# A change to a kernel

A Trainium2 kernel in raw Bass. Each change is traced through the code before it is run; then its result is given, and at the end why.

## The kernel

This version passes the check below.

~~~python
from contextlib import ExitStack
from types import SimpleNamespace
import concourse.bass as bass
from concourse import mybir
ALU = mybir.AluOpType
ACT = mybir.ActivationFunctionType
AX = mybir.AxisListType
F32 = mybir.dt.float32
F32R = mybir.dt.float32r
BF16 = mybir.dt.bfloat16
U32 = mybir.dt.uint32
P = 128
EPS = 1e-5
NEG = -1e30
def wait(eng, sem, value):
    if not (isinstance(value, int) and value <= 0):
        eng.wait_ge(sem, value)
def build(nc, x, noise, ln1_w, ln1_b, ln2_w, ln2_b, Wq, Wk, Wv, Wo, bo, Wr, br, Wn, bn, Wsk, bsk,
          W1, b1, W2, b2, out):
    B, T, C = x.shape
    H, _, HS = Wq.shape
    E, _, HF = W1.shape
    K = 2
    N = B * T
    J = 4
    G = J * P
    NG = N // G
    NB = P // T
    CH = HF // P
    MG = K * N // G + E
    ER = N + G
    RW = 132
    LW = 96
    NL = 2 * E + 1
    FAR = 1 << 24
    SCALE = float(C) ** -0.5
    assert C == P and HS == 32 and T == 32 and H * HS == C and NG % 2 == 0 and MG % 2 == 0
    xt = x.rearrange("b t c -> (b t) c").rearrange("(n p) c -> p n c", p=P)
    noise_t = noise.rearrange("b t e -> (b t) e").rearrange("(n p) e -> p n e", p=P)
    out_t = out.rearrange("b t c -> (b t) c").rearrange("(n p) c -> p n c", p=P)
    rows = nc.dram_tensor("expert_rows", [E * ER + E * G, RW], F32, kind="Internal").ap()
    results = nc.dram_tensor("expert_results", [K * N, C], F32, kind="Internal").ap()
    results_t = results.rearrange("(k n p) c -> p k n c", k=K, p=P)
    wsplit = nc.dram_tensor("split_weights", [E * P, 4 * HF], F32, kind="Internal").ap()
    biases = nc.dram_tensor("biases", [E * P, CH + 1], F32, kind="Internal").ap()
    ctx = ExitStack()
    with ctx:
        def sb(name, shape, dt=F32):
            return ctx.enter_context(nc.sbuf_tensor(name, shape, dt))
        def sem(name):
            return ctx.enter_context(nc.semaphore(name))
        ident = sb("ident", [P, P])
        before = sb("before", [P, P], BF16)
        ones = sb("ones", [P, P], BF16)
        zeros = sb("zeros", [P, P])
        causal = sb("causal", [P, T])
        in_batch = sb("in_batch", [P, NB, T])
        expert_no = sb("expert_no", [P, E])
        wq = sb("wq", [C, H, HS])
        wk = sb("wk", [C, H, HS])
        wv = sb("wv", [C, H, HS])
        wo = sb("wo", [C, C])
        wrouter = sb("wrouter", [C, LW])
        brouter = sb("brouter", [P, NL])
        bo_row = sb("bo_row", [P, C])
        norm1 = sb("norm1", [C, 2])
        norm2 = sb("norm2", [C, 2])
        one = sb("one", [P, 1])
        xres = sb("xres", [P, N // P, C])
        noise_sb = sb("noise_sb", [P, N // P, E])
        gates = sb("gates", [P, N // P, K])
        fill = sb("fill", [P, E])
        stats = sb("stats", [P, 2, J, 6])
        moments = sb("moments", [P, 2, J, 2])
        var_eps = sb("var_eps", [P, 2, J])
        log_var = sb("log_var", [P, 2, J])
        rstd0 = sb("rstd0", [P, 2, J])
        newt_a = sb("newt_a", [P, 2, J])
        newt_b = sb("newt_b", [P, 2, J])
        rstd = sb("rstd", [P, 2, J])
        z1 = sb("z1", [P, 2, J, C])
        z2 = sb("z2", [P, 2, J, C])
        hT = sb("hT", [C, G])
        qT = sb("qT", [C, G])
        kT = sb("kT", [C, G])
        v_sb = sb("v_sb", [P, 2, J, C])
        sc = sb("sc", [P, H, J, T])
        sc_m = sb("sc_m", [P, H, J, T])
        smax = sb("smax", [P, H, J])
        probs = sb("probs", [P, H, J, T])
        psum_row = sb("psum_row", [P, H, J])
        prec = sb("prec", [P, H, J])
        pn = sb("pn", [P, H, J, T])
        pT = sb("pT", [P, 2, H, J, T])
        oT = sb("oT", [C, J, NB, T])
        nT = sb("nT", [C, G])
        logit = sb("logit", [P, J, NL])
        nabs = sb("nabs", [P, J, E])
        nexp = sb("nexp", [P, J, E])
        nlog = sb("nlog", [P, J, E])
        spl = sb("spl", [P, J, E])
        nsp = sb("nsp", [P, J, E])
        noisy = sb("noisy", [P, J, E])
        top = sb("top", [P, J, 8])
        top_i = sb("top_i", [P, J, 8], U32)
        top_f = sb("top_f", [P, K, J])
        hot = sb("hot", [P, K, J, E])
        hot_any = sb("hot_any", [P, J, E], BF16)
        gdiff = sb("gdiff", [P, J])
        gexp = sb("gexp", [P, J])
        gden = sb("gden", [P, J])
        gfirst = sb("gfirst", [P, J])
        gsecond = sb("gsecond", [P, J])
        keep = sb("keep", [P, J])
        rowno = sb("rowno", [P, J, E])
        rowhot = sb("rowhot", [P, K * J, E])
        rows_of = sb("rows_of", [P, 2, K * J], U32)
        token = sb("token", [P, K, J])
        pay = sb("pay", [P, 2, K, J, RW])
        blocks_of = sb("blocks_of", [P, E])
        over = sb("over", [P, E, NG])
        steps512 = sb("steps512", [P, NG])
        below = sb("below", [P, E, E])
        ends3 = sb("ends3", [P, E, E])
        ends = sb("ends", [P, E])
        block_no = sb("block_no", [P, MG])
        past = sb("past", [P, MG, E])
        jump = sb("jump", [P, E])
        past_jump = sb("past_jump", [P, MG, E])
        exp_f = sb("exp_f", [P, MG])
        row_f = sb("row_f", [P, MG])
        weights_at = sb("weights_at", [P, MG], U32)
        rows_at = sb("rows_at", [P, MG], U32)
        fill_u = sb("fill_u", [P, E], U32)
        region_no = sb("region_no", [P, E])
        count = sb("count", [P, E])
        row_part = sb("row_part", [P, MG])
        blank = sb("blank", [P, J, RW])
        wraw = sb("wraw", [P, 2 * HF])
        wcut = sb("wcut", [P, 4 * HF], F32R)
        bias_t = sb("bias_t", [P, E, CH + 1])
        wexp = sb("wexp", [P, 2, 4 * HF], F32R)
        bexp = sb("bexp", [P, 2, CH + 1])
        xg = sb("xg", [P, 2, J, RW])
        words = sb("words", [P, 2, J], U32)
        x32 = sb("x32", [C, G])
        xhi = sb("xhi", [C, 2, G], F32R)
        xlo = sb("xlo", [C, 2, G], F32R)
        h32 = sb("h32", [P, 2, G])
        hhi = sb("hhi", [P, CH, G], F32R)
        hlo = sb("hlo", [P, CH, G], F32R)
        yT = sb("yT", [C, G])
        yrow = sb("yrow", [P, 2, J, C])
        yin = pay[:, :, :, :, 0:C]
        half = z1
        fin = z2
        ps = ctx.enter_context(nc.psum_tensor("ps", [P, 8, 512], F32))
        s = SimpleNamespace(**{n: sem(n) for n in (
            "x_in0 x_in1 consts_in biases_in ident_set batch_mask causal_made mask_set pool_consts router_zeroed noise_in "
            "raw_in cut_high cut_low cut_out bias_out blank_set blank_word blank_out pay_zeroed "
            "norm1 norm1_log norm1_r0 norm2 norm2_log norm2_r0 "
            "z1T_made hT_made q_made q_copied k_made k_copied v_made v_copied s_made s_masked s_max s_less exp_made "
            "p_sum p_inv p_norm pT_made o_made oT_made wo_made x1_made bo_added "
            "z2T_made nT_made logits_made route noise_exp noise_log gate_exp rank_made pay_word token_next pay_made "
            "sent0 sent1 "
            "table pads_out "
            "e_in0 e_in1 w_in0 w_in1 words_kept xgT_made x32_made x_hi x_lo h_made h32_made h_hi h_lo y_made yT_made yrow_made yrow_copied "
            "res_out0 res_out1 "
            "f_in0 f_in1 f_half f_made f_out0 f_out1").split()})
        norm_step, norm_log, norm_r0 = [s.norm1, s.norm2], [s.norm1_log, s.norm2_log], [s.norm1_r0, s.norm2_r0]
        x_in, sent, e_in, w_in = ([s.x_in0, s.x_in1], [s.sent0, s.sent1], [s.e_in0, s.e_in1],
                                 [s.w_in0, s.w_in1])
        res_out, f_in, f_out = [s.res_out0, s.res_out1], [s.f_in0, s.f_in1], [s.f_out0, s.f_out1]
        NORM = 7
        ROUTE = 21
        SENT = 16 * K * J
        CONSTS = 16 * 11
        TABLE = 13
        pay_u = pay[:].bitcast(U32)
        blank_u = blank[:].bitcast(U32)
        xg_u = xg[:].bitcast(U32)
        def pair(n, par, per):
            if isinstance(n, int):
                return (n // 2) * per
            return n * (per // 2) - par * (per // 2)
        def tiles(a, n):
            return a[:, bass.ds(n * J, J), :]
        def tile(a, n, j):
            return a[:, bass.ds(n * J + j, 1), :]
        def pipeline(eng, step):
            for t in range(-2, 3):
                step(t, t % 2)
            with eng.Fori(3, NG - 4, 2) as t:
                step(t, 1)
                step(t + 1, 0)
            for t in range(NG - 3, NG + 3):
                step(t, t % 2)
        def apart(eng, *waits):
            known = [(q, v if isinstance(v, int) else eng.to_reg(v)) for q, v in waits]
            if not all(isinstance(v, int) for _, v in known):
                eng.wait_ge(s.pool_consts, 1)
            for q, v in known:
                wait(eng, q, v)
        def live(n):
            return not isinstance(n, int) or 0 <= n < NG
        def upto(n):
            return min(n, NG) if isinstance(n, int) else n
        block = ctx.enter_context(nc.Block())
        @block.sync
        def _(sp):
            def load_x(n, par):
                apart(sp, (s.norm1, (n - 1) * NORM))
                sp.dma_start(tiles(xres, n), xt[:, bass.ds(n * J, J), :]).then_inc(x_in[par], 16)
            load_x(0, 0)
            load_x(1, 1)
            sp.dma_start(norm1[:, 0:1], ln1_w.unsqueeze(1)).then_inc(s.consts_in, 16)
            sp.dma_start(norm1[:, 1:2], ln1_b.unsqueeze(1)).then_inc(s.consts_in, 16)
            sp.dma_start(norm2[:, 0:1], ln2_w.unsqueeze(1)).then_inc(s.consts_in, 16)
            sp.dma_start(norm2[:, 1:2], ln2_b.unsqueeze(1)).then_inc(s.consts_in, 16)
            sp.dma_start(wq[:], Wq.rearrange("h c s -> c h s")).then_inc(s.consts_in, 16)
            sp.dma_start(wk[:], Wk.rearrange("h c s -> c h s")).then_inc(s.consts_in, 16)
            sp.dma_start(wv[:], Wv.rearrange("h c s -> c h s")).then_inc(s.consts_in, 16)
            sp.dma_start(wo[:], Wo).then_inc(s.consts_in, 16)
            sp.wait_ge(s.router_zeroed, 1)
            sp.dma_start(wrouter[:, 0:E], Wr).then_inc(s.consts_in, 16)
            sp.dma_start(wrouter[:, E:2 * E], Wn).then_inc(s.consts_in, 16)
            sp.dma_start(wrouter[:, 2 * E:NL], Wsk).then_inc(s.consts_in, 16)
            sp.dma_start(bo_row[:], bo.partition_broadcast(P)).then_inc(s.biases_in, 16)
            sp.dma_start(brouter[:, 0:E], br.partition_broadcast(P)).then_inc(s.biases_in, 16)
            sp.dma_start(brouter[:, E:2 * E], bn.partition_broadcast(P)).then_inc(s.biases_in, 16)
            sp.dma_start(brouter[:, 2 * E:NL], bsk.partition_broadcast(P)).then_inc(s.biases_in, 16)
            sp.dma_start(noise_sb[:], noise_t).then_inc(s.noise_in, 16)
            with sp.Fori(2, NG - 1, 2) as n:
                load_x(n, 0)
                load_x(n + 1, 1)
            with nc.allow_non_contiguous_dma(reason="a few KB of biases"):
                for e in range(E):
                    sp.dma_start(bias_t[:, e, 0:CH], b1[e].rearrange("(k p) -> p k", p=P)).then_inc(s.biases_in, 16)
                    sp.dma_start(bias_t[:, e, CH:CH + 1], b2[e].unsqueeze(1)).then_inc(s.biases_in, 16)
            sp.wait_ge(s.biases_in, 16 * (4 + 2 * E))
            sp.dma_start(biases.rearrange("(e p) k -> p e k", p=P), bias_t[:]).then_inc(s.bias_out, 16)
            sp.wait_ge(s.blank_word, 1)
            for e in range(E):
                sp.dma_start(rows[E * ER + e * G:E * ER + (e + 1) * G, :].rearrange("(p j) c -> p j c", j=J),
                             blank[:]).then_inc(s.blank_out, 16)
            sp.wait_ge(s.table, TABLE)
            for e in range(E):
                first = sp.value_load(fill_u[0:1, e:e + 1], min_val=0, max_val=E * ER - G)
                sp.dma_start(rows[bass.ds(first, G), :].rearrange("(p j) c -> p j c", j=J),
                             blank[:]).then_inc(s.pads_out, 16)
            sp.wait_ge(s.blank_out, 16 * E)
            sp.wait_ge(s.pads_out, 16 * E)
            sp.wait_ge(s.bias_out, 16)
            sp.wait_ge(s.cut_out, 16 * E)
            for q in sent:
                sp.wait_ge(q, SENT * NG // 2)
            def load_block(i, par):
                row = sp.value_load(rows_at[0:1, bass.ds(i, 1)], min_val=0, max_val=E * ER + (E - 1) * G)
                at = sp.value_load(weights_at[0:1, bass.ds(i, 1)], min_val=0, max_val=(E - 1) * P)
                apart(sp, (s.x32_made, i - 1),
                          (s.words_kept, i - 1))
                sp.dma_start(xg[:, par], rows[bass.ds(row, G), :].rearrange("(p j) c -> p j c", j=J)
                             ).then_inc(e_in[par], 16)
                apart(sp, (s.yT_made, i - 1))
                sp.dma_start(wexp[:, par].bitcast(F32), wsplit[bass.ds(at, P), :]).then_inc(w_in[par], 16)
                sp.dma_start(bexp[:, par], biases[bass.ds(at, P), :]).then_inc(w_in[par], 16)
            load_block(0, 0)
            load_block(1, 1)
            with sp.Fori(2, MG - 1, 2) as i:
                load_block(i, 0)
                load_block(i + 1, 1)
            for q in res_out:
                sp.wait_ge(q, 16 * J * MG // 2)
            def load_results(n, par):
                apart(sp, (s.f_made, n - 1))
                for k in range(K):
                    sp.dma_start(yin[:, par, k], results_t[:, k, bass.ds(n * J, J), :]).then_inc(f_in[par], 16)
            load_results(0, 0)
            load_results(1, 1)
            with sp.Fori(2, NG - 1, 2) as n:
                load_results(n, 0)
                load_results(n + 1, 1)
        @block.tensor
        def _(pe):
            def transposes(to, of, ready):
                for j in range(J):
                    m = nc.tensor.transpose(to[:, j * P:(j + 1) * P], of[:, j], ident[:])
                m.then_inc(ready, 1)
            def step(t, par):
                odd = 1 - par
                n = t
                if live(n):
                    apart(pe, (s.k_copied, n + 1),
                              (s.oT_made, n - 1))
                    for j in range(J):
                        for b in range(NB):
                            for h in range(H):
                                at = slice(j * P + b * T, j * P + (b + 1) * T)
                                m = nc.tensor.matmul(ps[b * T:(b + 1) * T, h, j * T:(j + 1) * T],
                                                     qT[h * HS:(h + 1) * HS, at], kT[h * HS:(h + 1) * HS, at],
                                                     start=True, stop=True,
                                                     tile_position=(h * HS, b * T))
                    m.then_inc(s.s_made, 1)
                n = t + 1
                if live(n):
                    pe.wait_ge(s.norm1, (n + 1) * NORM)
                    wait(pe, s.x1_made, n - 2)
                    transposes(ps[:, 4, :], z1[:, odd], s.z1T_made)
                n = t - 2
                if live(n):
                    pe.wait_ge(s.norm2, (n + 1) * NORM)
                    wait(pe, s.k_copied, upto(n + 3))
                    transposes(ps[:, 6, :], z2[:, par], s.z2T_made)
                n = t + 1
                if live(n):
                    pe.wait_ge(s.hT_made, n + 1)
                    nc.tensor.matmul(ps[:, 4, :], wq[:].rearrange("c h s -> c (h s)"), hT[:],
                                     start=True, stop=True).then_inc(s.q_made, 1)
                    wait(pe, s.nT_made, n - 2)
                    nc.tensor.matmul(ps[:, 6, :], wk[:].rearrange("c h s -> c (h s)"), hT[:],
                                     start=True, stop=True).then_inc(s.k_made, 1)
                n = t - 3
                if live(n):
                    pe.wait_ge(s.route, n * ROUTE + 10)
                    wait(pe, s.route, n * ROUTE)
                    for j in range(J):
                        rank = ps[:, 7, 384 + j * E:384 + (j + 1) * E]
                        nc.tensor.matmul(rank, before[:], hot_any[:, j, :], start=True, stop=(j == 0))
                        for i in range(j):
                            nc.tensor.matmul(rank, ones[:], hot_any[:, i, :], start=False, stop=(i == j - 1))
                    for j in range(J):
                        m = nc.tensor.matmul(ps[:, 7, 416:416 + E], ones[:], hot_any[:, j, :],
                                             start=(j == 0), stop=(j == J - 1))
                    m.then_inc(s.rank_made, 1)
                n = t - 1
                if live(n):
                    apart(pe, (s.pT_made, n + 1),
                              (s.s_masked, upto(n + 2)))
                    for j in range(J):
                        for h in range(H):
                            for b in range(NB):
                                m = nc.tensor.matmul(ps[h * HS:(h + 1) * HS, b, P + j * T:P + (j + 1) * T],
                                                     v_sb[b * T:(b + 1) * T, odd, j, h * HS:(h + 1) * HS],
                                                     pT[b * T:(b + 1) * T, odd, h, j, :], start=True, stop=True,
                                                     tile_position=(b * T, h * HS))
                    m.then_inc(s.o_made, 1)
                n = t + 1
                if live(n):
                    wait(pe, s.v_copied, n)
                    for j in range(J):
                        m = nc.tensor.matmul(ps[:, 5, j * P:(j + 1) * P], hT[:, j * P:(j + 1) * P],
                                             wv[:].rearrange("c h s -> c (h s)"), start=True, stop=True)
                    m.then_inc(s.v_made, 1)
                n = t - 1
                if live(n):
                    pe.wait_ge(s.oT_made, n + 1)
                    wait(pe, s.q_copied, upto(n + 3))
                    for j in range(J):
                        m = nc.tensor.matmul(ps[:, 4, j * P:(j + 1) * P], oT[:, j].rearrange("c b t -> c (b t)"),
                                             wo[:], start=True, stop=True)
                    m.then_inc(s.wo_made, 1)
                n = t - 2
                if live(n):
                    pe.wait_ge(s.nT_made, n + 1)
                    wait(pe, s.route, n * ROUTE)
                    for j in range(J):
                        m = nc.tensor.matmul(ps[:, 7, j * LW:(j + 1) * LW], nT[:, j * P:(j + 1) * P], wrouter[:],
                                             start=True, stop=True)
                    m.then_inc(s.logits_made, 1)
            pe.wait_ge(s.pool_consts, 1)
            pe.wait_ge(s.consts_in, CONSTS)
            pipeline(nc.tensor, step)
            def rows_in(i, par):
                pe.wait_ge(e_in[par], pair(i, par, 16) + 16)
                wait(pe, s.x32_made, i)
                transposes(ps[:, 5, :], xg[:, par, :, 0:C], s.xgT_made)
            def rows_out(i):
                wait(pe, s.yT_made, i + 1)
                wait(pe, s.yrow_copied, i)
                transposes(ps[:, 6, :], yT[:].rearrange("c (j p) -> c j p", j=J), s.yrow_made)
            def experts(i, par, first=False, last=False):
                pe.wait_ge(s.x_lo, i + 1)
                pe.wait_ge(w_in[par], pair(i, par, 32) + 32)
                for c in range(CH):
                    w_hi = wexp[:, par, c * P:(c + 1) * P]
                    w_lo = wexp[:, par, 2 * HF + c * P:2 * HF + (c + 1) * P]
                    wait(pe, s.h32_made, (i - 1) * CH + c + 1)
                    nc.tensor.matmul(ps[:, c, :], w_hi, xhi[:, par], start=True, stop=False)
                    nc.tensor.matmul(ps[:, c, :], w_hi, xlo[:, par], start=False, stop=False)
                    nc.tensor.matmul(ps[:, c, :], w_lo, xhi[:, par], start=False, stop=True).then_inc(s.h_made, 1)
                if not last:
                    rows_in(i + 1, 1 - par)
                if not first:
                    rows_out(i - 1)
                wait(pe, s.yT_made, i)
                for c in range(CH):
                    w_hi = wexp[:, par, HF + c * P:HF + (c + 1) * P]
                    w_lo = wexp[:, par, 3 * HF + c * P:3 * HF + (c + 1) * P]
                    pe.wait_ge(s.h_lo, i * CH + c + 1)
                    nc.tensor.matmul(ps[:, 4, :], w_hi, hhi[:, c], start=(c == 0), stop=False)
                    nc.tensor.matmul(ps[:, 4, :], w_lo, hhi[:, c], start=False, stop=False)
                    m = nc.tensor.matmul(ps[:, 4, :], w_hi, hlo[:, c], start=False, stop=(c == CH - 1))
                m.then_inc(s.y_made, 1)
            pe.wait_ge(s.route, NG * ROUTE)
            pe.wait_ge(s.x1_made, NG)
            pe.wait_ge(s.nT_made, NG)
            rows_in(0, 0)
            experts(0, 0, first=True)
            with nc.tensor.Fori(1, MG - 2, 2) as i:
                experts(i, 1)
                experts(i + 1, 0)
            experts(MG - 1, 1, last=True)
            rows_out(MG - 1)
        @block.scalar
        def _(act):
            def norm_power(w, n):
                act.wait_ge(norm_step[w], n * NORM + 3)
                nc.scalar.activation(log_var[:, w], var_eps[:, w], ACT.Ln).then_inc(norm_log[w], 1)
                act.wait_ge(norm_log[w], n + 1)
                nc.scalar.activation(rstd0[:, w], log_var[:, w], ACT.Exp, scale=-0.5).then_inc(norm_r0[w], 1)
            def step(t, par):
                odd = 1 - par
                n = t + 2
                if live(n):
                    norm_power(0, n)
                n = t - 3
                if live(n):
                    act.wait_ge(s.route, n * ROUTE + 2)
                    nc.scalar.activation(nexp[:], nabs[:], ACT.Exp, scale=-1.0).then_inc(s.noise_exp, 1)
                    act.wait_ge(s.noise_exp, n + 1)
                    nc.scalar.activation(nlog[:], nexp[:], ACT.Ln, bias=one[:]).then_inc(s.noise_log, 1)
                n = t + 1
                if live(n):
                    act.wait_ge(s.z1T_made, n + 1)
                    wait(act, s.v_made, n)
                    nc.scalar.activation(hT[:], ps[:, 4, :], ACT.Identity, bias=norm1[:, 1:2],
                                         scale=norm1[:, 0:1]).then_inc(s.hT_made, 1)
                n = t - 2
                if live(n):
                    act.wait_ge(s.z2T_made, n + 1)
                    wait(act, s.logits_made, n)
                    nc.scalar.activation(nT[:], ps[:, 6, :], ACT.Identity, bias=norm2[:, 1:2],
                                         scale=norm2[:, 0:1]).then_inc(s.nT_made, 1)
                n = t
                if live(n):
                    act.wait_ge(s.s_less, n + 1)
                    wait(act, s.p_norm, n)
                    nc.scalar.activation(probs[:], sc_m[:], ACT.Exp, scale=SCALE).then_inc(s.exp_made, 1)
                n = t - 3
                if live(n):
                    act.wait_ge(s.route, n * ROUTE + 11)
                    nc.scalar.activation(gexp[:], gdiff[:], ACT.Exp).then_inc(s.gate_exp, 1)
                n = t + 1
                if live(n):
                    act.wait_ge(s.q_made, n + 1)
                    wait(act, s.s_made, n)
                    nc.scalar.activation(qT[:], ps[:, 4, :], ACT.Copy).then_inc(s.q_copied, 1)
                    act.wait_ge(s.k_made, n + 1)
                    nc.scalar.activation(kT[:], ps[:, 6, :], ACT.Copy).then_inc(s.k_copied, 1)
                n = t - 1
                if live(n):
                    act.wait_ge(s.o_made, n + 1)
                    wait(act, s.wo_made, n)
                    nc.scalar.activation(oT[:], ps[:, 0:NB, P:2 * P].rearrange("c b (j t) -> c j b t", t=T),
                                         ACT.Copy).then_inc(s.oT_made, 1)
                n = t + 1
                if live(n):
                    act.wait_ge(s.v_made, n + 1)
                    wait(act, s.o_made, n - 1)
                    nc.scalar.activation(v_sb[:, odd].rearrange("p j c -> p (j c)"), ps[:, 5, :],
                                         ACT.Copy).then_inc(s.v_copied, 1)
                n = t - 1
                if live(n):
                    norm_power(1, n)
            act.wait_ge(s.consts_in, CONSTS)
            act.wait_ge(s.pool_consts, 1)
            pipeline(nc.scalar, step)
            def affine_rows(i):
                act.wait_ge(s.xgT_made, i + 1)
                wait(act, s.x_lo, i)
                nc.scalar.activation(x32[:], ps[:, 5, :], ACT.Identity, bias=norm2[:, 1:2],
                                     scale=norm2[:, 0:1]).then_inc(s.x32_made, 1)
            def experts(i, par, last=False):
                for c in range(CH):
                    act.wait_ge(s.h_made, i * CH + c + 1)
                    wait(act, s.h_lo, i * CH + c - 1)
                    nc.scalar.activation(h32[:, c % 2], ps[:, c, :], ACT.Relu,
                                         bias=bexp[:, par, c:c + 1]).then_inc(s.h32_made, 1)
                if not last:
                    affine_rows(i + 1)
                act.wait_ge(s.y_made, i + 1)
                wait(act, s.yrow_made, i)
                nc.scalar.activation(yT[:], ps[:, 4, :], ACT.Identity,
                                     bias=bexp[:, par, CH:CH + 1]).then_inc(s.yT_made, 1)
            affine_rows(0)
            experts(0, 0)
            with nc.scalar.Fori(1, MG - 2, 2) as i:
                experts(i, 1)
                experts(i + 1, 0)
            experts(MG - 1, 1, last=True)
            def store(n, par):
                act.wait_ge(s.f_made, n + 1)
                act.dma_start(out_t[:, bass.ds(n * J, J), :], fin[:, par]).then_inc(f_out[par], 16)
            with nc.scalar.Fori(0, NG - 1, 2) as n:
                store(n, 0)
                store(n + 1, 1)
            for q in f_out:
                act.wait_ge(q, 16 * NG // 2)
        @block.vector
        def _(dve):
            ev = nc.vector
            def norm_stats(w, n):
                for j in range(J):
                    m = ev.bn_stats(stats[:, w, j:j + 1], tile(xres, n, j))
                m.then_inc(norm_step[w], 1)
                apart(dve, (norm_step[w], n * NORM + 1))
                for j in range(J):
                    m = ev.bn_aggr(moments[:, w, j], stats[:, w, j])
                m.then_inc(norm_step[w], 1)
                dve.wait_ge(norm_step[w], n * NORM + 2)
                ev.tensor_scalar(var_eps[:, w], moments[:, w, :, 1], EPS, None, ALU.add).then_inc(norm_step[w], 1)
            def norm_rows(w, n, z):
                dve.wait_ge(norm_r0[w], n + 1)
                ev.tensor_tensor(newt_a[:, w], rstd0[:, w], rstd0[:, w], ALU.mult).then_inc(norm_step[w], 1)
                dve.wait_ge(norm_step[w], n * NORM + 4)
                ev.scalar_tensor_tensor(newt_b[:, w], newt_a[:, w], -0.5, var_eps[:, w], ALU.mult,
                                        ALU.mult).then_inc(norm_step[w], 1)
                dve.wait_ge(norm_step[w], n * NORM + 5)
                ev.scalar_tensor_tensor(rstd[:, w], newt_b[:, w], 1.5, rstd0[:, w], ALU.add,
                                        ALU.mult).then_inc(norm_step[w], 1)
                dve.wait_ge(norm_step[w], n * NORM + 6)
                for j in range(J):
                    m = ev.tensor_scalar(z[:, j:j + 1], tile(xres, n, j), moments[:, w, j, 0:1], rstd[:, w, j:j + 1],
                                         ALU.subtract, ALU.mult)
                m.then_inc(norm_step[w], 1)
            def step(t, par):
                odd = 1 - par
                n = t + 2
                if live(n):
                    apart(dve, (x_in[par], pair(n, par, 16) + 16))
                    norm_stats(0, n)
                n = t - 3
                if live(n):
                    dve.wait_ge(s.logits_made, n + 1)
                    ev.tensor_tensor(logit[:], ps[:, 7, 0:J * LW].rearrange("p (j l) -> p j l", j=J)[:, :, 0:NL],
                                     brouter[:].unsqueeze(1).to_broadcast([P, J, NL]), ALU.add).then_inc(s.route, 1)
                    dve.wait_ge(s.route, n * ROUTE + 1)
                    zn = logit[:, :, E:2 * E]
                    ev.scalar_tensor_tensor(nabs[:], zn, -1.0, zn, ALU.mult, ALU.max).then_inc(s.route, 1)
                n = t + 2
                if live(n):
                    wait(dve, s.z1T_made, n - 1)
                    norm_rows(0, n, z1[:, par])
                n = t - 3
                if live(n):
                    zn = logit[:, :, E:2 * E]
                    dve.wait_ge(s.noise_log, n + 1)
                    ev.scalar_tensor_tensor(spl[:], zn, 0.0, nlog[:], ALU.max, ALU.add).then_inc(s.route, 1)
                    dve.wait_ge(s.route, n * ROUTE + 3)
                    ev.tensor_tensor(nsp[:], spl[:], tiles(noise_sb, n), ALU.mult).then_inc(s.route, 1)
                    dve.wait_ge(s.route, n * ROUTE + 4)
                    ev.tensor_tensor(noisy[:], nsp[:], logit[:, :, 0:E], ALU.add).then_inc(s.route, 1)
                    apart(dve, (s.route, n * ROUTE + 5))
                    for j in range(J):
                        m = ev.max(top[:, j], noisy[:, j])
                    m.then_inc(s.route, 1)
                    apart(dve, (s.route, n * ROUTE + 6))
                    for j in range(J):
                        m = ev.max_index(top_i[:, j], top[:, j], noisy[:, j])
                    m.then_inc(s.route, 1)
                    dve.wait_ge(s.route, n * ROUTE + 7)
                    ev.tensor_copy(top_f[:], top_i[:, :, 0:K].rearrange("p j k -> p k j")).then_inc(s.route, 1)
                    dve.wait_ge(s.route, n * ROUTE + 8)
                    ev.tensor_tensor(hot[:].rearrange("p k j e -> p (k j) e"),
                                     top_f[:].rearrange("p k j -> p (k j)").unsqueeze(2).to_broadcast([P, K * J, E]),
                                     expert_no[:].unsqueeze(1).to_broadcast([P, K * J, E]),
                                     ALU.is_equal).then_inc(s.route, 1)
                    dve.wait_ge(s.route, n * ROUTE + 9)
                    wait(dve, s.rank_made, n)
                    ev.tensor_tensor(hot_any[:], hot[:, 0], hot[:, 1], ALU.add).then_inc(s.route, 1)
                    ev.tensor_tensor(gdiff[:], top[:, :, 1], top[:, :, 0], ALU.subtract).then_inc(s.route, 1)
                n = t
                if live(n):
                    dve.wait_ge(s.s_made, n + 1)
                    ev.tensor_tensor(sc[:], ps[:, 0:H, 0:P].rearrange("p h (j u) -> p h j u", u=T),
                                     causal[:].unsqueeze(1).unsqueeze(1).to_broadcast([P, H, J, T]),
                                     ALU.add).then_inc(s.s_masked, 1)
                    dve.wait_ge(s.s_masked, n + 1)
                    ev.tensor_reduce(smax[:], sc[:], AX.X, ALU.max).then_inc(s.s_max, 1)
                    dve.wait_ge(s.s_max, n + 1)
                    wait(dve, s.exp_made, n)
                    ev.tensor_tensor(sc_m[:], sc[:], smax[:].unsqueeze(3).to_broadcast([P, H, J, T]),
                                     ALU.subtract).then_inc(s.s_less, 1)
                n = t - 3
                if live(n):
                    ev.tensor_scalar(keep[:], logit[:, :, 2 * E], 0.0, None, ALU.is_le).then_inc(s.route, 1)
                    dve.wait_ge(s.gate_exp, n + 1)
                    ev.tensor_scalar(gden[:], gexp[:], 1.0, None, ALU.add).then_inc(s.route, 1)
                    dve.wait_ge(s.route, n * ROUTE + 13)
                    ev.reciprocal(gfirst[:], gden[:]).then_inc(s.route, 1)
                    dve.wait_ge(s.route, n * ROUTE + 14)
                    ev.tensor_tensor(tiles(gates, n)[:, :, 0:1], gfirst[:].unsqueeze(2), keep[:].unsqueeze(2),
                                     ALU.mult).then_inc(s.route, 1)
                    ev.tensor_tensor(gsecond[:], gexp[:], gfirst[:], ALU.mult).then_inc(s.route, 1)
                    dve.wait_ge(s.route, n * ROUTE + 16)
                    ev.tensor_tensor(tiles(gates, n)[:, :, 1:2], gsecond[:].unsqueeze(2), keep[:].unsqueeze(2),
                                     ALU.mult).then_inc(s.route, 1)
                n = t
                if live(n):
                    dve.wait_ge(s.exp_made, n + 1)
                    ev.tensor_reduce(psum_row[:], probs[:], AX.X, ALU.add).then_inc(s.p_sum, 1)
                    dve.wait_ge(s.p_sum, n + 1)
                    ev.reciprocal(prec[:], psum_row[:]).then_inc(s.p_inv, 1)
                    dve.wait_ge(s.p_inv, n + 1)
                    ev.tensor_tensor(pn[:], probs[:], prec[:].unsqueeze(3).to_broadcast([P, H, J, T]),
                                     ALU.mult).then_inc(s.p_norm, 1)
                    dve.wait_ge(s.p_norm, n + 1)
                    wait(dve, s.o_made, n - 1)
                    ev.transpose(pT[:, par].rearrange("p h j t -> p (h j t)"),
                                 pn[:].rearrange("p h j t -> p (h j t)")).then_inc(s.pT_made, 1)
                n = t - 3
                if live(n):
                    dve.wait_ge(s.rank_made, n + 1)
                    ev.tensor_tensor(rowno[:], ps[:, 7, 384:384 + J * E].rearrange("p (j e) -> p j e", e=E),
                                     fill[:].unsqueeze(1).to_broadcast([P, J, E]), ALU.add).then_inc(s.route, 1)
                    dve.wait_ge(s.route, n * ROUTE + 18)
                    for k in range(K):
                        m = ev.tensor_tensor(rowhot[:, k * J:(k + 1) * J], hot[:, k], rowno[:], ALU.mult)
                    m.then_inc(s.route, 1)
                    dve.wait_ge(s.route, n * ROUTE + 19)
                    wait(dve, sent[odd], pair(n, odd, SENT))
                    with nc.allow_low_precision(reason="a sum of row numbers below 2 ** 24"):
                        ev.tensor_reduce(rows_of[:, odd], rowhot[:], AX.X, ALU.add).then_inc(s.route, 1)
                    ev.tensor_tensor(fill[:], fill[:], ps[:, 7, 416:416 + E], ALU.add).then_inc(s.route, 1)
                n = t - 1
                if live(n):
                    dve.wait_ge(s.wo_made, n + 1)
                    dve.wait_ge(s.bo_added, n + 1)
                    ev.tensor_tensor(tiles(xres, n), ps[:, 4, :].rearrange("p (j c) -> p j c", j=J), tiles(xres, n),
                                     ALU.add).then_inc(s.x1_made, 1)
                    apart(dve, (s.x1_made, n + 1))
                    norm_stats(1, n)
                    wait(dve, s.z2T_made, n - 1)
                    wait(dve, s.pay_made, n - 1)
                    norm_rows(1, n, z2[:, odd])
            dve.wait_ge(s.pool_consts, 1)
            ev.tensor_reduce(causal[:], in_batch[:].rearrange("p b u -> p u b"), AX.X, ALU.add).then_inc(s.causal_made, 1)
            dve.wait_ge(s.causal_made, 1)
            dve.wait_ge(s.biases_in, 16 * 4)
            dve.wait_ge(s.noise_in, 16)
            pipeline(nc.vector, step)
            dve.wait_ge(s.route, NG * ROUTE)
            ev.tensor_tensor(count[:], fill[:], region_no[:], ALU.subtract).then_inc(s.table, 1)
            dve.wait_ge(s.table, 1)
            ev.tensor_tensor(over[:], count[:].unsqueeze(2).to_broadcast([P, E, NG]),
                             steps512[:].unsqueeze(1).to_broadcast([P, E, NG]), ALU.is_gt).then_inc(s.table, 1)
            dve.wait_ge(s.table, 2)
            ev.tensor_reduce(blocks_of[:], over[:], AX.X, ALU.add).then_inc(s.table, 1)
            dve.wait_ge(s.table, 3)
            ev.tensor_tensor(ends3[:], below[:], blocks_of[:].unsqueeze(1).to_broadcast([P, E, E]),
                             ALU.mult).then_inc(s.table, 1)
            dve.wait_ge(s.table, 4)
            ev.tensor_reduce(ends[:], ends3[:], AX.X, ALU.add).then_inc(s.table, 1)
            ev.tensor_scalar(jump[:], blocks_of[:], float(-G), float(ER), ALU.mult, ALU.add).then_inc(s.table, 1)
            dve.wait_ge(s.table, 6)
            ev.tensor_tensor(past[:], ends[:].unsqueeze(1).to_broadcast([P, MG, E]),
                             block_no[:].unsqueeze(2).to_broadcast([P, MG, E]), ALU.is_le).then_inc(s.table, 1)
            dve.wait_ge(s.table, 7)
            ev.tensor_tensor(past_jump[:], past[:], jump[:].unsqueeze(1).to_broadcast([P, MG, E]),
                             ALU.mult).then_inc(s.table, 1)
            ev.tensor_reduce(exp_f[:], past[:], AX.X, ALU.add).then_inc(s.table, 1)
            dve.wait_ge(s.table, 9)
            ev.tensor_reduce(row_part[:], past_jump[:], AX.X, ALU.add).then_inc(s.table, 1)
            ev.tensor_scalar(weights_at[:], exp_f[:], float(E - 1), float(P), ALU.min, ALU.mult).then_inc(s.table, 1)
            dve.wait_ge(s.table, 11)
            ev.scalar_tensor_tensor(rows_at[:], block_no[:], float(G), row_part[:], ALU.mult,
                                    ALU.add).then_inc(s.table, 1)
            ev.tensor_copy(fill_u[:], fill[:]).then_inc(s.table, 1)
            def split_rows(i, par):
                dve.wait_ge(s.x32_made, i + 1)
                wait(dve, s.h_made, (i - 1) * CH)
                ev.tensor_copy(xhi[:, par], x32[:]).then_inc(s.x_hi, 1)
                dve.wait_ge(s.x_hi, i + 1)
                ev.tensor_tensor(xlo[:, par], x32[:], xhi[:, par].bitcast(F32), ALU.subtract).then_inc(s.x_lo, 1)
            def copy_rows(i, par):
                dve.wait_ge(s.yrow_made, i + 1)
                wait(dve, res_out[par], pair(i, par, 16 * J))
                ev.tensor_copy(yrow[:, par].rearrange("p j c -> p (j c)"), ps[:, 6, :]).then_inc(s.yrow_copied, 1)
            def experts(i, par, first=False, last=False):
                wait(dve, s.y_made, i)
                for c in range(CH):
                    dve.wait_ge(s.h32_made, i * CH + c + 1)
                    ev.tensor_copy(hhi[:, c], h32[:, c % 2]).then_inc(s.h_hi, 1)
                    dve.wait_ge(s.h_hi, i * CH + c + 1)
                    ev.tensor_tensor(hlo[:, c], h32[:, c % 2], hhi[:, c].bitcast(F32), ALU.subtract).then_inc(s.h_lo, 1)
                    if c == 1:
                        wait(dve, res_out[par], pair(i, par, 16 * J))
                        ev.tensor_copy(words[:, par], xg_u[:, par, :, C]).then_inc(s.words_kept, 1)
                if not last:
                    split_rows(i + 1, 1 - par)
                if not first:
                    copy_rows(i - 1, 1 - par)
            split_rows(0, 0)
            experts(0, 0, first=True)
            with nc.vector.Fori(1, MG - 2, 2) as i:
                experts(i, 1)
                experts(i + 1, 0)
            experts(MG - 1, 1, last=True)
            copy_rows(MG - 1, 1)
            def combine(n, par):
                dve.wait_ge(f_in[par], pair(n, par, 32) + 32)
                for j in range(J):
                    m = ev.scalar_tensor_tensor(half[:, par, j:j + 1], yin[:, par, 0, j:j + 1],
                                                tile(gates, n, j)[:, 0, 0:1], tile(xres, n, j), ALU.mult, ALU.add)
                m.then_inc(s.f_half, 1)
                dve.wait_ge(s.f_half, n + 1)
                wait(dve, f_out[par], pair(n, par, 16))
                for j in range(J):
                    m = ev.scalar_tensor_tensor(fin[:, par, j:j + 1], yin[:, par, 1, j:j + 1],
                                                tile(gates, n, j)[:, 0, 1:2], half[:, par, j:j + 1], ALU.mult, ALU.add)
                m.then_inc(s.f_made, 1)
            combine(0, 0)
            combine(1, 1)
            with nc.vector.Fori(2, NG - 1, 2) as n:
                combine(n, 0)
                combine(n + 1, 1)
        @block.gpsimd
        def _(pool):
            g = nc.gpsimd
            g.memset(wrouter[:], 0.0).then_inc(s.router_zeroed, 1)
            g.memset(ident[:], 0.0).then_inc(s.ident_set, 1)
            g.memset(in_batch[:], 0.0).then_inc(s.mask_set, 1)
            g.memset(before[:], 1.0).then_inc(s.mask_set, 1)
            g.memset(below[:], 1.0).then_inc(s.mask_set, 1)
            g.memset(ones[:], 1.0)
            g.memset(one[:], 1.0)
            g.iota(expert_no[:], [[1, E]], base=0, channel_multiplier=0, allow_small_or_imprecise_dtypes=True)
            g.iota(fill[:], [[ER, E]], base=0, channel_multiplier=0, allow_small_or_imprecise_dtypes=True)
            g.iota(region_no[:], [[ER, E]], base=0, channel_multiplier=0, allow_small_or_imprecise_dtypes=True)
            g.iota(steps512[:], [[G, NG]], base=0, channel_multiplier=0, allow_small_or_imprecise_dtypes=True)
            g.iota(block_no[:], [[1, MG]], base=0, channel_multiplier=0, allow_small_or_imprecise_dtypes=True)
            pool.wait_ge(s.ident_set, 1)
            g.affine_select(ident[:], ident[:], pattern=[[-1, P]], compare_op=ALU.not_equal, fill=1.0, base=0,
                            channel_multiplier=1)
            pool.wait_ge(s.mask_set, 3)
            g.affine_select(in_batch[:], in_batch[:], pattern=[[-T, NB], [-1, T]], compare_op=ALU.is_ge, fill=NEG,
                            base=0, channel_multiplier=1).then_inc(s.batch_mask, 1)
            pool.wait_ge(s.batch_mask, 1)
            g.affine_select(in_batch[:], in_batch[:], pattern=[[-T, NB], [0, T]], compare_op=ALU.is_ge, fill=0.0,
                            base=0, channel_multiplier=1)
            g.affine_select(before[:], before[:], pattern=[[1, P]], compare_op=ALU.is_gt, fill=0.0, base=0,
                            channel_multiplier=-1)
            g.affine_select(below[:], below[:], pattern=[[1, E], [-1, E]], compare_op=ALU.is_ge, fill=0.0, base=0,
                            channel_multiplier=0).then_inc(s.pool_consts, 1)
            g.iota(token[:], [[N, K], [P, J]], base=0, channel_multiplier=1,
                   allow_small_or_imprecise_dtypes=True).then_inc(s.token_next, 1)
            g.memset(pay[:], 0.0).then_inc(s.pay_zeroed, 1)
            g.memset(blank[:], 0.0).then_inc(s.blank_set, 1)
            pool.wait_ge(s.blank_set, 1)
            g.iota(blank_u[:, :, C:C + 1], [[0, J]], base=FAR, channel_multiplier=0).then_inc(s.blank_word, 1)
            def load_raw(e):
                pool.dma_start(wraw[:, 0:HF], W1[e]).then_inc(s.raw_in, 16)
                pool.dma_start(wraw[:, HF:2 * HF].rearrange("p (k c) -> p k c", c=C),
                               W2[e].rearrange("(k p) c -> p k c", p=P)).then_inc(s.raw_in, 16)
            def split_weights(e):
                pool.wait_ge(s.raw_in, 32 * (e + 1))
                wait(pool, s.cut_out, 16 * e)
                g.tensor_copy(wcut[:, 0:2 * HF], wraw[:]).then_inc(s.cut_high, 1)
                pool.wait_ge(s.cut_high, e + 1)
                g.tensor_tensor(wcut[:, 2 * HF:4 * HF], wraw[:], wcut[:, 0:2 * HF].bitcast(F32),
                                ALU.subtract).then_inc(s.cut_low, 1)
                pool.wait_ge(s.cut_low, e + 1)
                pool.dma_start(wsplit[e * P:(e + 1) * P, :], wcut[:].bitcast(F32)).then_inc(s.cut_out, 16)
                if e + 1 < E:
                    load_raw(e + 1)
            def step(t, par):
                odd = 1 - par
                n = t - 2
                if live(n):
                    apart(pool, (s.norm2, (n + 1) * NORM),
                                (sent[par], pair(n, par, SENT)))
                    for k in range(K):
                        g.tensor_copy(pay[:, par, k, :, 0:C], z2[:, par])
                    apart(pool, (s.token_next, n + 1))
                    g.tensor_copy(pay_u[:, par, :, :, C], token[:]).then_inc(s.pay_made, 1)
                    apart(pool, (s.pay_made, n + 1))
                    g.tensor_scalar(token[:], token[:], float(G), None, ALU.add).then_inc(s.token_next, 1)
                n = t + 2
                if live(n):
                    apart(pool, (s.norm1, (n + 1) * NORM))
                    g.tensor_tensor(tiles(xres, n), tiles(xres, n), bo_row[:].unsqueeze(1).to_broadcast([P, J, C]),
                                    ALU.add).then_inc(s.bo_added, 1)
                n = t - 3
                if live(n):
                    apart(pool, (s.route, n * ROUTE + 20),
                                (s.pay_made, n + 1))
                    for k in range(K):
                        for j in range(J):
                            g.indirect_dma_start(rows, bass.IndirectOffsetOnAxis(
                                ap=rows_of[:, odd, k * J + j:k * J + j + 1], axis=0),
                                pay[:, odd, k, j, :], None).then_inc(sent[odd], 16)
                if isinstance(t, int):
                    e = t + 2 if t < NG // 2 else t - (NG - 3) + 5
                    if e < E:
                        split_weights(e)
            pool.wait_ge(s.pay_zeroed, 1)
            pool.wait_ge(s.biases_in, 16 * 4)
            load_raw(0)
            pipeline(nc.gpsimd, step)
            def scatter(i, par):
                apart(pool, (s.yrow_copied, i + 1))
                for j in range(J):
                    g.indirect_dma_start(results, bass.IndirectOffsetOnAxis(ap=words[:, par, j:j + 1], axis=0),
                                         yrow[:, par, j, :], None, bounds_check=K * N - 1,
                                         oob_is_err=False).then_inc(res_out[par], 16)
            with nc.gpsimd.Fori(0, MG - 1, 2) as i:
                scatter(i, 0)
                scatter(i + 1, 1)
_INS = ['r_x', 'r_noise', 'L0_rec_ln1_w', 'L0_rec_ln1_b', 'L0_rec_ln2_w', 'L0_rec_ln2_b', 'L0_rec_Wq', 'L0_rec_Wk',
        'L0_rec_Wv', 'L0_rec_Wo', 'L0_rec_bo', 'L0_rec_Wr', 'L0_rec_br', 'L0_rec_Wn', 'L0_rec_bn', 'L0_rec_Wsk',
        'L0_rec_bsk', 'L0_rec_W1', 'L0_rec_b1', 'L0_rec_W2', 'L0_rec_b2']
def kernel(**inputs):
    import numpy as _np
    import concourse.bacc as _bacc
    from concourse import mybir as _mybir
    from concourse.bass_utils import run_bass_kernel_spmd as _run
    nc = _bacc.Bacc("TRN2", target_bir_lowering=False, num_devices=1)
    arrays, args = {}, []
    for name in _INS:
        a = _np.ascontiguousarray(inputs[name])
        arrays[f"in_{name}"] = a
        args.append(nc.dram_tensor(f"in_{name}", a.shape, _mybir.dt.from_np(a.dtype), kind="ExternalInput").ap())
    out = nc.dram_tensor("out_0", inputs['r_x'].shape, _mybir.dt.float32, kind="ExternalOutput").ap()
    build(nc, *args, out)
    r = _run(nc, [arrays], core_ids=[0])
    return r.results[0]["out_0"]
~~~

## The check

Each version is built for the chip and then run in the instruction-level simulator with its race detector on. The run must end, and the outputs must be finite and agree with the reference within bounds. A version can fail by a data race, a semaphore race, a deadlock, NaN or inf, wrong values, a read of memory that it has not written, or a refusal by the build. The simulator fills memory that was never written with NaN and refuses most reads of bytes that still belong to an earlier tile.

## Change 1, to the kernel above

~~~diff
--- before.py
+++ after.py
@@ -188,9 +188,9 @@
         def tile(a, n, j):
             return a[:, bass.ds(n * J + j, 1), :]
         def pipeline(eng, step):
-            for t in range(-2, 3):
+            for t in range(-2, 5):
                 step(t, t % 2)
-            with eng.Fori(3, NG - 4, 2) as t:
+            with eng.Fori(5, NG - 4, 2) as t:
                 step(t, 1)
                 step(t + 1, 0)
             for t in range(NG - 3, NG + 3):
@@ -406,7 +406,9 @@
             pe.wait_ge(s.nT_made, NG)
             rows_in(0, 0)
             experts(0, 0, first=True)
-            with nc.tensor.Fori(1, MG - 2, 2) as i:
+            experts(1, 1)
+            experts(2, 0)
+            with nc.tensor.Fori(3, MG - 2, 2) as i:
                 experts(i, 1)
                 experts(i + 1, 0)
             experts(MG - 1, 1, last=True)
@@ -702,7 +704,9 @@
                     copy_rows(i - 1, 1 - par)
             split_rows(0, 0)
             experts(0, 0, first=True)
-            with nc.vector.Fori(1, MG - 2, 2) as i:
+            experts(1, 1)
+            experts(2, 0)
+            with nc.vector.Fori(3, MG - 2, 2) as i:
                 experts(i, 1)
                 experts(i + 1, 0)
             experts(MG - 1, 1, last=True)
@@ -800,7 +804,7 @@
                                 ap=rows_of[:, odd, k * J + j:k * J + j + 1], axis=0),
                                 pay[:, odd, k, j, :], None).then_inc(sent[odd], 16)
                 if isinstance(t, int):
-                    e = t + 2 if t < NG // 2 else t - (NG - 3) + 5
+                    e = t + 2 if t < NG // 2 else t - (NG - 3) + 7
                     if e < E:
                         split_weights(e)
             pool.wait_ge(s.pay_zeroed, 1)
~~~

### Trace

1. The diff, hunk by hunk.
- Hunk 1, `pipeline`: the unrolled head grows from t = -2..2 to t = -2..4, and the `Fori` starts at 5 instead of 3. It covers the PE, ACT, DVE and Pool streams, and so every attention and routing buffer and semaphore.
- Hunk 2, PE experts: blocks 1 and 2 are written out, and the loop starts at 3.
- Hunk 3, DVE experts: the same peel. The ACT expert loop, the Pool scatter loop and the SP load loops are unchanged.
- Hunk 4, Pool: the tail index for `split_weights` becomes `t - (NG - 3) + 7`. It touches `wraw`, `wcut`, `wsplit`, `raw_in`, `cut_high`, `cut_low` and `cut_out`.

2. Sizes. The input shapes are not printed. `ev.max` gives 8 values over E entries, and the rank columns 384 + 4E must end at 416, where the totals begin, so E = 8. PSUM banks 0..CH-1 hold h and bank 4 holds y, so CH is at most 4. G = 512, NG is even and MG = 2·NG + 8. The exact NG is open.

3. Are all t values run exactly once? The old `Fori(3, NG - 4, 2)` has an exclusive end: 3, 5, ..., NG-5, each with t+1, so it ends at NG-4 and the tail begins at NG-3. The new loop gives 5, ..., NG-5 with the same end. For NG = 16 the head is -2..4, the loop is 5..12 and the tail is 13..18. For NG = 8 the loop's range would be empty, with the head ending at 4 and the tail starting at 5. Only NG of 6 or less would repeat t = 3 and 4. A kernel with a rolled steady loop for this stage makes such a small NG unlikely.

4. Parity in the head. The loop called `step(t, 1)` for t = 3 and `step(t + 1, 0)` for t = 4. The head calls `step(t, t % 2)`, giving 1 and 0. The first new loop trip has t = 5 with par 1 and t = 6 with par 0, so slots match.

5. Does `pair` agree between integer and register? Integer: `(n // 2) * per`. Register: `n * (per // 2) - par * (per // 2)`. At t = 3, DVE prepares n = 5 in x_in[1]: integer 2·16 + 16 = 48; register 5·8 - 8 + 16 = 48. For `sent` at t = 3, n = 1 in the Pool stage gives integer 0 and register 64 - 64 = 0. At t = 4, n = 2: both give 128, which are the eight scatters of group 0.

6. `live` and `upto` at t = 3, 4. The n = t - 3 stages get n = 0 and 1 and are live. The t + 2 stages get 5 and 6, below NG for NG of at least 8. `upto(n + 3)` for n = t - 2 is 4 and 5, below NG. The same stages are emitted as in the loop.

7. First routing pass as integers, n = 0 at t = 3. `wait(pe, s.route, 0)`, `wait(dve, s.rank_made, 0)` and `wait(dve, sent[0], 0)` are dropped because the value is at most 0. A wait for 0 holds nothing back, so no edge is lost. At n = 1 the PE waits `route >= 31` before the rank matmul and `route >= 21` as well, the same numbers the register computed. PE's logits stage at t = 3 has n = 1 and `wait(pe, s.route, 21)`. That value comes after group 0's DVE reads of bank 7, its last being the `fill` add, increment 21.

8. Does the lost `pool_consts` wait in `apart` matter? With register values, `apart` adds `eng.wait_ge(s.pool_consts, 1)`; integers omit it. PE, ACT and DVE each wait on `pool_consts` before `pipeline`. Who protects the Pool side? Reads of constants made by Pool in its step are `token` and `pay`, guarded by `token_next` and `pay_zeroed`. Neither depends on the omitted wait.

9. Same-engine hazards in Pool at t = 3. `pay` for n = 1 is copied after `norm2 >= 14` and `sent[1] >= 0`; `token` is read after `token_next >= 2`. The scatter for n = 0 waits `route >= 20` and `pay_made >= 1`. The value 20 can only be reached once the `rows_of` reduce has been counted, or through the later `fill` increment on the same in-order DVE queue; these numbers are identical to the loop's.

10. Weight splitting. Head: t = -2..4 gives e = 0..6 if t < NG//2. For NG = 8, t = 4 fails that test and gives 4 - 5 + 7 = 6, which agrees. Tail: t = NG-3 gives 7, then 8 and above are rejected by `e < E`. So e = 0..7 run once, in order. `raw_in` waits are 32(e+1): e = 5 needs 192, supplied by `load_raw(5)` from e = 4. e = 7 needs 256, from the load issued at t = 4. SP's `cut_out >= 128` is met.

11. Could the earlier splits race or block? Overwriting `wcut` waits `cut_out >= 16e`; the next `wraw` load is issued after `cut_low >= e + 1`, following both reads. These waits depend only on Pool's own earlier DMAs and compute, so no cycle forms. The DMA page of the Trainium skill says the full increment means that all data has landed, and each wait asks for full totals.

12. Expert peel on PE. Old order: 0, loop 1..MG-2, then MG-1. New order: 0, 1, 2, loop 3..MG-2, then MG-1. MG is even, so the last pair is MG-3, MG-2. At i = 1: `w_in[1] >= 32`, `rows_in(2, 0)` waits `e_in[0] >= 16 + 16 = 32`, `rows_out(0)` waits `yT_made >= 1`. At i = 2: `w_in[0] >= 64`. Loop i = 3 gives w_in[1]: 3·16 - 16 + 32 = 64, right for its second load.

13. Expert peel on DVE. At i = 1, `res_out[1]` needs 0; at i = 2, `res_out[0]` needs 64, the four scatters of block 0. `copy_rows(1, 1)` runs in i = 2 and needs 0 on `res_out[1]`. `split_rows(2, 0)` waits `h_made >= 0`, skipped, because `(i - 1) * CH` with i = 1 there gives 0 for split_rows(1), while split_rows(2) has (2-1)·4 = 4. Correction: it waits `h_made >= 4`, the reads of xhi[0] by block 0, as in the loop.

14. Does ACT keep matching while still rolled? Its stream is 0, loop from 1, then MG-1, and emits the same increments: 4 `h32_made`, one `x32_made`, one `yT_made` per block. Whether an engine's block is rolled does not alter its counts.

15. Operands and space. No buffer, access shape or dtype is new. Integer `bass.ds` slices already serve t = 0..2 and the tail.

16. Weighing. Every engine keeps the same dynamic instruction order, except that splits 5 and 6 move earlier. The riskiest changed access is `wcut`/`wraw` at e = 5, 6, closed by `wait(pool, s.cut_out, 16 * e)` and the `cut_low` wait. What remains includes an unprinted NG of 6 or less, which looks improbable. The forecast is a pass.

Verdict before the run: it passes the check (chance of passing: 93 in 100).

### Result

The version passed the check.

## Why change 1 passed

A near version failed with a data race:

~~~text
RaceCondition: Single-core race (core 0)
READ(wcut) without proper synchronization with prior op WRITE(wcut) which is Pool instruction #424, but this READ is only synchronized with Pool instructions through #413.
Prior Instruction I-5446 :  PL TensorCopy wait:S[cut_out]>=80 out=[dt.float32r@wcut_set:[[2048, 128], [1, 1024]]] in=[dt.float32@wraw_set:[[1024, 128], [1, 1024]]]  update:S[cut_high]++1
Current Instruction I-5448 :  PL TensorTensor wait:S[cut_high]>=6 out=[dt.float32r@wcut_set+1024:[[2048, 128], [1, 1024]]] in=[dt.float32@wraw_set:[[1024, 128], [1, 1024]], dt.float32@wcut_set:[[2048, 128], [1, 1024]]] op=AluOpType.subtract  update:S[cut_low]++1
~~~

From that version to this one:

~~~diff
--- before.py
+++ after.py
@@ -805,5 +805,5 @@
                                 pay[:, odd, k, j, :], None).then_inc(sent[odd], 16)
                 if isinstance(t, int):
-                    e = t + 2 if t < NG // 2 else t - (NG - 3) + 5
+                    e = t + 2 if t < NG // 2 else t - (NG - 3) + 7
                     if e < E:
                         split_weights(e)
~~~

The fragile place is `e = t + 2 if t < NG // 2 else t - (NG - 3) + 7`. The longer head `range(-2, 5)` already runs `split_weights` for e = 0 to 6. The tail must therefore start at 7: t = NG - 3 gives 7, and later steps fail `e < E` with E = 8. Each e runs once, so `pool.wait_ge(s.cut_high, e + 1)` can be met only by that e's own `tensor_copy`.

The near version kept `+ 5`, so the tail ran e = 5 again. The message shows this call: I-5446 waits `S[cut_out]>=80` (16·5) and I-5448 waits `S[cut_high]>=6` (5 + 1). The head had already raised `cut_high` to 7, so the second wait was met before I-5446 had finished. Nothing then ordered the read of the first half of `wcut` after its write. Queue order did not count, as the message says: the read is "only synchronized with Pool instructions through #413", while the write is #424.

The deciding rule comes from the code and the message: a threshold computed from e protects only if e has not run before. What the repeated split would do on the chip is not run.

The trace in hindsight. The forecast was right. Step 10 decided it by counting e = 0 to 7 once each; step 11's waits hold only on that count.

Step 16 is false in "except that splits 5 and 6 move earlier": split 7 moves too, from t = NG - 1 under `+ 5` to t = NG - 3 under `+ 7`. Step 13's "waits `h_made >= 0`" is false; it corrects itself to 4. Step 16 credits `cut_out` and `cut_low`, while the wait that failed in the near version was on `cut_high`.

Steps 3 and 16 left NG of 6 or less as a guess. The pass settles it, since such an NG would repeat whole pipeline steps. The near message naming e = 5 also makes NG = 8 unlikely, because there its head would have repeated e = 4 first.

To carry over. When a pipeline's unrolled head grows and one-off work is indexed from the step number, list every index that head and tail produce. A repeated index makes its cumulative semaphore waits already met, so they no longer order the work.
